# A change to a kernel

A Trainium2 kernel in Tile for eight cores. Each change is traced through the code before it is run; then its result is given, and at the end why.

## The inputs

From the reference program:

~~~python
kernel_name = 'mk_decoder_postln_d1_seqx_r8_ae8476'
~~~

The reference program's inputs, by name, type and shape, before any split over the cores:

~~~text
x: bfloat16 [16, 56, 128]
ctx_1024: bfloat16 [16, 1500, 128]
mask_1x1xSxS2_ff0: bfloat16 [1, 1, 56, 1500]
L0_attn_Wq: bfloat16 [128, 128]
L0_attn_bq: bfloat16 [128]
L0_attn_Wk: bfloat16 [128, 128]
L0_attn_bk: bfloat16 [128]
L0_attn_Wv: bfloat16 [128, 128]
L0_attn_bv: bfloat16 [128]
L0_attn_Wo: bfloat16 [128, 128]
L0_attn_bo: bfloat16 [128]
L0_attn_slopes: bfloat16 [16]
L0_xattn_Wq: bfloat16 [128, 128]
L0_xattn_bq: bfloat16 [128]
L0_xattn_Wk: bfloat16 [128, 128]
L0_xattn_bk: bfloat16 [128]
L0_xattn_Wv: bfloat16 [128, 128]
L0_xattn_bv: bfloat16 [128]
L0_xattn_Wo: bfloat16 [128, 128]
L0_xattn_bo: bfloat16 [128]
L0_ffn_shared_w1: bfloat16 [512, 128]
L0_ffn_shared_b1: bfloat16 [512]
L0_ffn_shared_w2: bfloat16 [128, 512]
L0_ffn_shared_b2: bfloat16 [128]
L0_ffn_router_w: bfloat16 [8, 128]
L0_ffn_router_b: bfloat16 [8]
L0_ffn_spec_w1: bfloat16 [8, 512, 128]
L0_ffn_spec_b1: bfloat16 [8, 512]
L0_ffn_spec_w2: bfloat16 [8, 128, 512]
L0_ffn_spec_b2: bfloat16 [8, 128]
~~~

## The kernel

This version passes the check below. Parts that the changes do not touch are left out, as marked.

~~~python
import math
import ml_dtypes
import numpy as np
import concourse.bass as bass
import concourse.tile as tile
from concourse import mybir
BF = mybir.dt.bfloat16
F32 = mybir.dt.float32
AF = mybir.ActivationFunctionType
ALU = mybir.AluOpType
AX = mybir.AxisListType
NB = 2
Q = 56
TOK = NB * Q
D = 128
KT = 12
KP = 125
SK = 1500
NE = 8
FF = 512
# ... lines 21 to 25 left out
    return {
        "x": (CORES, None, None),
        "ctx_1024": (CORES, None, None),
        "L0_ffn_spec_w1": (CORES, None, None),
        "L0_ffn_spec_w2": (CORES, None, None),
    }
def _tables():
    p = np.arange(128)
    own = ((p[:, None] % 64) // 8 == np.arange(8)[None, :]).astype(np.float32)
    kpos = np.zeros((128, 64), np.float32)
    lim = np.zeros((128, 2), np.float32)
    for base in (0, 64):
        kpos[base, :Q] = np.arange(Q) - (Q - 1)
        kpos[base + 1, :Q] = np.arange(Q)
        lim[base, 1] = 3e38
        lim[base + 1, 0] = -3e38
    m4 = ((p[:, None] % 32) // 8 == np.arange(4)[None, :]).astype(np.float32)
# ... lines 43 to 48 stand in the diff
    ins = {k: v[tuple(slice(None) for _ in v.shape)] for k, v in ins.items()}
    out = outs[0][:, :, :]
    bt_np = _tables()
    bt_d = nc.inline_tensor(bt_np, name="bt_tab")
    NBT = bt_np.shape[1]
    with (
        tc.sbuf_pool(name="cst", bufs=1) as cst,
        tc.sbuf_pool(name="wrk", bufs=1) as wrk,
        tc.sbuf_pool(name="prob", bufs=3) as prob,
        tc.manual_schedule(),
    ):
        psA_cm = tc.psum_pool(name="psA", bufs=1)
        psA = psA_cm.__enter__()
        def bank(slot, name, dtype=F32):
            return psA.tile([128, 512] if dtype == F32 else [128, 1024], dtype, name=name, tag=f"a{slot}", bufs=1)
        bt = cst.tile([128, NBT], BF, name="bt")
        x_sb = cst.tile([TOK, D], BF, name="x_sb")
        w1 = [cst.tile([128, D], BF, name=f"w1_{i}") for i in range(4)]
        w2 = [cst.tile([128, D], BF, name=f"w2_{i}") for i in range(4)]
        ctxT = [cst.tile([128, SK], BF, name=f"ctxT{b}") for b in range(NB)]
        ctxr = cst.tile([NB * REM, D], BF, name="ctxr")
        bcol = [cst.tile([128, 1], BF, name=f"bcol{i}") for i in range(6)]
        sl = cst.tile([128, 8], BF, name="sl")
        msk = cst.tile([2 * Q, SK // 2], BF, name="msk")
        mskt = cst.tile([128, 2 * KP], BF, name="mskt")
        rtw = cst.tile([NE, D], BF, name="rtw")
        shw1 = cst.tile([128, 4, D], BF, name="shw1")
        shw2 = cst.tile([128, FF], BF, name="shw2")
        spw1 = cst.tile([128, 4, D], BF, name="spw1")
        spw2 = cst.tile([128, FF], BF, name="spw2")
        zrow = cst.tile([128, 3, D], BF, name="zrow")
        b2m = cst.tile([128, D], BF, name="b2m")
        b1r = cst.tile([128, D], BF, name="b1r")
        ones = cst.tile([128, 32], BF, name="ones")
        one0 = cst.tile([128, TOK], BF, name="one0")
        epsc = cst.tile([128, 1], F32, name="epsc")
        mhalf = cst.tile([128, 1], F32, name="mhalf")
        xT = wrk.tile([128, NB, 64], BF, name="xT")
        v1 = wrk.tile([128, 16, NB, 9], BF, name="v1")
        combp = wrk.tile([128, 128], BF, name="combp")
        warmer = cst.tile([128, 512], BF, name="warmer")
        SP.dma_start(out=x_sb[:], in_=ins["x"].rearrange("b q d -> (b q) d"))
        ACT.dma_start(out=bt[:], in_=bt_d[:, :])
        SP.dma_start(out=w1[0][:], in_=ins["L0_attn_Wq"])
        ACT.dma_start(out=w1[1][:], in_=ins["L0_attn_Wk"])
        ACT.preload_act_table_set("natural_log_exp_and_others")
        SP.dma_start(out=w1[2][:], in_=ins["L0_attn_Wv"])
        SP.dma_start(out=w2[1][:], in_=ins["L0_xattn_Wk"])
        SP.dma_start_transpose(out=ctxT[0][:, :SK - REM], in_=ins["ctx_1024"][0, :SK - REM])
        ACT.dma_start(out=w1[3][:], in_=ins["L0_attn_Wo"])
        ACT.dma_start(out=w2[2][:], in_=ins["L0_xattn_Wv"])
        SP.dma_start(out=ctxr[:], in_=ins["ctx_1024"][:, SK - REM:])
        SP.dma_start(out=w2[0][:], in_=ins["L0_xattn_Wq"])
        for h in range(2):
            SP.dma_start(out=msk[Q * h:Q * h + Q], in_=ins["mask_1x1xSxS2_ff0"][0, 0, :, SK // 2 * h:SK // 2 * (h + 1)])
        SP.dma_start(out=spw1[:], in_=ins["L0_ffn_spec_w1"][0].rearrange("(c p) d -> p c d", c=4))
        SP.dma_start(out=spw2[:], in_=ins["L0_ffn_spec_w2"][0])
        SP.dma_start_transpose(out=ctxT[1][:, :SK - REM], in_=ins["ctx_1024"][1, :SK - REM])
        SP.dma_start(out=shw1[:], in_=ins["L0_ffn_shared_w1"].rearrange("(c p) d -> p c d", c=4))
        SP.dma_start(out=shw2[:], in_=ins["L0_ffn_shared_w2"])
        SP.dma_start(out=w2[3][:], in_=ins["L0_xattn_Wo"])
        for r in range(2):
            SP.dma_start(out=mskt[64 * r:64 * r + Q], in_=ins["mask_1x1xSxS2_ff0"][0, 0, :, SK - 2 * KP:])
        def bias_col(i, n):
            POOL.dma_start(out=bcol[i][:], in_=ins[n].unsqueeze(1))
        for r in range(2):
            POOL.dma_start(out=sl[64 * r:64 * r + 64, :],
                           in_=ins["L0_attn_slopes"][8 * r:8 * r + 8].unsqueeze(0).to_broadcast([64, 8]))
# ... lines 117 to 120 left out
        DVE.memset(zrow[:], 0.0)
        POOL.dma_start(out=zrow[0:1, 0], in_=ins["L0_attn_bo"].unsqueeze(0))
        slr = cst.tile([128, 8, Q], BF, name="slr")
        lim = bt[:, 200:202]
        POOL.tensor_scalar(out=slr[:], in0=sl[:].unsqueeze(2).to_broadcast([128, 8, Q]), scalar1=lim[:, 0:1],
# ... lines 126 to 129 left out
        DVE.memset(v1[:], 0.0)
        for b in range(NB):
            DVE.memset(v1[64 * b:64 * b + Q, :, b, 8:9], 1.0)
        DVE.memset(epsc[:], EPS)
        DVE.memset(one0[:], 0.0)
        DVE.memset(one0[0:1, :], 1.0)
        DVE.memset(b1r[:], 0.0)
        DVE.memset(b2m[:], 0.0)
        DVE.memset(combp[:], 0.0)
        DVE.memset(combp[:, 8:9], 1.0)
        DVE.memset(ones[:], 1.0)
        DVE.memset(mhalf[:], -0.5)
        DVE.memset(warmer[:], 0.0)
        POOL.dma_start(out=zrow[0:1, 1], in_=ins["L0_xattn_bo"].unsqueeze(0))
        POOL.dma_start(out=b2m[0:8], in_=ins["L0_ffn_spec_b2"])
        POOL.dma_start(out=b2m[8:9], in_=ins["L0_ffn_shared_b2"].unsqueeze(0))
        POOL.dma_start(out=zrow[0:1, 2, :NE], in_=ins["L0_ffn_router_b"].unsqueeze(0))
        POOL.dma_start(out=rtw[:], in_=ins["L0_ffn_router_w"])
        POOL.dma_start(out=b1r[0:4], in_=ins["L0_ffn_shared_b1"].rearrange("(c p) -> c p", c=4))
        POOL.dma_start(out=b1r[4:36], in_=ins["L0_ffn_spec_b1"].rearrange("e (c p) -> (e c) p", c=4))
        o = 0
        ident = bt[:, o:o + 128]; o += 128
        own8 = bt[:, o:o + 8]; o += 8
        kpos = bt[:, o:o + 64]; o += 64
        lim = bt[:, o:o + 2]; o += 2
        m4 = bt[:, o:o + 4]; o += 4
        eq = bt[:, o:o + Q]; o += Q
        def ln_stats(r, name):
            st = wrk.tile([TOK, 6], F32, name=name + "_st")
            mv = wrk.tile([TOK, 2], F32, name=name + "_mv")
            DVE.bn_stats(out=st[:], in_=r)
            DVE.bn_aggr(out=mv[:], in_=st[:])
            return mv
        def rstd_act(mv, name):
            rs = wrk.tile([TOK, 1], F32, name=name + "_rs")
            lv = wrk.tile([TOK, 1], F32, name=name + "_lv")
            ACT.activation(out=lv[:], in_=mv[:, 1:2], func=AF.Ln, bias=epsc[:TOK, 0:1])
            ACT.activation(out=rs[:], in_=lv[:], func=AF.Exp, scale=-0.5)
            return rs
        def rstd_pool(mv, name):
            rs = wrk.tile([TOK, 1], F32, name=name + "_rs")
            ve = wrk.tile([TOK, 1], F32, name=name + "_ve")
            DVE.tensor_scalar(out=ve[:], in0=mv[:, 1:2], scalar1=EPS, scalar2=None, op0=ALU.add)
            POOL.tensor_tensor(out=rs[:], in0=ve[:], in1=mhalf[:TOK], op=ALU.pow)
            return rs
        def normalise(mv, rs, r, o):
            DVE.tensor_scalar(out=o, in0=r, scalar1=mv[:, 0:1], scalar2=rs[:, 0:1], op0=ALU.subtract, op1=ALU.mult)
        def w_T(slot, w, name, evict):
            pt = bank(slot, name + "_p", BF)
# ... lines 179 to 186 left out
        def q_scale(qps, bias, name):
            qs = wrk.tile([128, TOK], BF, name=name + "_s")
            DVE.tensor_scalar(out=qs[:], in0=qps, scalar1=bias, scalar2=1.0 / math.sqrt(8.0), op0=ALU.add, op1=ALU.mult)
            return qs
        def q_block(qs, b, name):
            t = wrk.tile([128, 8, Q], BF, name=f"{name}_{b}")
            DVE.tensor_tensor(out=t[:], in0=qs[:, Q * b:Q * b + Q].unsqueeze(1).to_broadcast([128, 8, Q]),
                              in1=own[:], op=ALU.mult)
            return t
        def warm(slot, n, w=128):
            scratch = bank(slot, "scratch")
            for _ in range(n):
                PE.matmul(scratch[:, :w], ident, warmer[:, :w], start=True, stop=True)
        own = cst.tile([128, 8, Q], BF, name="own")
        k2 = [cst.tile([128, SK], BF, name=f"k2_{b}") for b in range(NB)]
        v2 = [cst.tile([KP, KT, D], BF, name=f"v2_{b}") for b in range(NB)]
        def keys(slot, b, h, evict):
            t = bank(slot, f"pk2_{b}{h}")
            PE.matmul(t[:, :500], wk2T, ctxT[b][:, 500 * h:500 * h + 500], start=True, stop=True)
            if evict == "act":
                ACT.activation(out=k2[b][:, 500 * h:500 * h + 500], in_=t[:, :500], func=AF.Identity, bias=bcol[3][:, 0:1])
            else:
                DVE.tensor_scalar(out=k2[b][:, 500 * h:500 * h + 500], in0=t[:, :500], scalar1=bcol[3][:, 0:1],
                                  scalar2=None, op0=ALU.add)
        def values_mm(b, h, t):
            for i in range(4):
                k = 4 * h + i
                PE.matmul(t[:KP, 128 * i:128 * i + 128], ctxT[b][:, KP * k:KP * k + KP], wv2T, start=True, stop=True)
        def values_out(b, h, t):
            DVE.tensor_copy(out=v2[b][:, 4 * h:4 * h + 4].rearrange("p t d -> p (t d)"), in_=t[:KP, :])
        px = bank(0, "px", BF)
        PE.transpose(px[:, :TOK], x_sb[:], ident[:TOK, :TOK])
        DVE.tensor_copy(out=xT[:, :, :Q], in_=px[:, :TOK].rearrange("p (b q) -> p b q", b=NB))
        wqT = w_T(1, w1[0], "wqT", by_dve)
        DVE.tensor_copy(out=own[:], in_=own8.unsqueeze(2).to_broadcast([128, 8, Q]))
        wkT = w_T(2, w1[1], "wkT", by_act)
        xTf = xT[:].rearrange("p b q -> p (b q)")
        pq = bank(4, "pq")
        PE.matmul(pq[:, :128], wqT, xTf, start=True, stop=True)
        pk = bank(5, "pk")
        PE.matmul(pk[:, :128], wkT, xTf, start=True, stop=True)
        kT = wrk.tile([128, NB, 64], BF, name="kT")
        qs1 = wrk.tile([128, NB, Q], BF, name="qs1")
        DVE.tensor_scalar(out=qs1[:], in0=pq[:, :128].rearrange("p (b q) -> p b q", b=NB)[:, :, :Q], scalar1=bcol[0][:, 0:1],
                          scalar2=1.0 / math.sqrt(8.0), op0=ALU.add, op1=ALU.mult)
        ACT.activation(out=kT[:].rearrange("p b q -> p (b q)"), in_=pk[:, :128], func=AF.Identity, bias=bcol[1][:, 0:1])
        qs1f = qs1[:].rearrange("p b q -> p (b q)")
        qb1 = [q_block(qs1f, b, "qb1") for b in range(NB)]
        wvT = w_T(3, w1[2], "wvT", by_act)
        s1 = [bank(6 + r, f"s1_{r}") for r in range(2)]
        def self_scores(b):
            for r in range(2):
                PE.matmul(s1[r][64 * b:64 * b + 64, :448], kT[64 * r:64 * r + 64, b],
                          qb1[b][64 * r:64 * r + 64].rearrange("p h q -> p (h q)"), start=True, stop=False)
        self_scores(0)
        pv = bank(0, "pv")
        PE.matmul(pv[:, :D], xTf, wvT, start=True, stop=True)
        self_scores(1)
        for r in range(2):
            for b in range(NB):
                PE.matmul(s1[r][64 * b:64 * b + 64, :448], kpos[64 * r:64 * r + 64, :],
                          slr[64 * r:64 * r + 64].rearrange("p h q -> p (h q)"), start=False, stop=True)
        for b in range(NB):
            DVE.tensor_copy(out=v1[64 * b:64 * b + Q, :, b, 0:8], in_=pv[64 * b:64 * b + Q, :D].rearrange("p (h d) -> p h d", d=8))
        p1 = wrk.tile([128, 2, 8, Q], BF, name="p1")
        for r in range(2):
            ACT.activation(out=p1[:, r].rearrange("p h q -> p (h q)"), in_=s1[r][:, :448], func=AF.Exp)
        wk2T = w_T(1, w2[1], "wk2T", by_dve)
        woT = w_T(2, w1[3], "woT", by_dve)
        prx = bank(3, "prx", BF)
        PE.transpose(prx[:, :NB * REM], ctxr[:], ident[:NB * REM, :NB * REM])
        for b in range(NB):
            DVE.tensor_copy(out=ctxT[b][:, SK - REM:], in_=prx[:, REM * b:REM * b + REM])
        wv2T = w_T(4, w2[2], "wv2T", by_dve)
        wq2T = w_T(0, w2[0], "wq2T", by_dve)
        pn = bank(5, "pn")
        for r in range(2):
            for h in range(8):
                e = 8 * r + h
                PE.matmul(pn[:Q, 18 * e:18 * e + 18], p1[:, r, h], v1[:, e].rearrange("p b n -> p (b n)"), start=True, stop=True)
        pn4 = pn[:Q, :288].rearrange("p (h b n) -> p h b n", h=16, b=NB)
        rd1 = wrk.tile([Q, 16, NB], F32, name="rd1")
        DVE.reciprocal(out=rd1[:], in_=pn4[:, :, :, 8])
        on1 = wrk.tile([Q, NB, 16, 8], BF, name="on1")
        DVE.tensor_tensor(out=on1[:].rearrange("p b h d -> p h b d"), in0=pn4[:, :, :, 0:8],
                          in1=rd1[:].unsqueeze(3).to_broadcast([Q, 16, NB, 8]), op=ALU.mult)
        keys(6, 0, 0, "act")
        keys(7, 0, 1, "act")
        pot = bank(2, "pot", BF)
        for b in range(NB):
            PE.transpose(pot[:, Q * b:Q * b + Q], on1[:, b].rearrange("p h d -> p (h d)"), ident[:Q, :Q])
        oT = wrk.tile([128, TOK], BF, name="oT")
        DVE.tensor_scalar(out=oT[:], in0=pot[:, :TOK], scalar1=bcol[2][:, 0:1], scalar2=None, op0=ALU.add)
        po1 = bank(3, "po1")
        PE.matmul(po1[:TOK, :D], ident[:TOK, :TOK], x_sb[:], start=True, stop=False)
        PE.matmul(po1[:TOK, :D], one0[:], zrow[:, 0], start=False, stop=False)
        keys(1, 0, 2, "act")
        PE.matmul(po1[:TOK, :D], oT[:], woT, start=False, stop=True)
        r1 = po1[:TOK, :D]
        mv1 = ln_stats(r1, "ln1")
        rs1 = rstd_act(mv1, "ln1")
        pm = bank(4, "pm", BF)
        for t in range(KT // 2):
            PE.transpose(pm[:KP, 128 * t:128 * t + 2 * Q], msk[:, KP * t:KP * t + KP], ident[:2 * Q, :2 * Q])
        em = cst.tile([KP, 2, KT // 2, Q], BF, name="em")
        ACT.activation(out=em[:].rearrange("p a t q -> p t a q"),
                       in_=pm[:KP, :768].rearrange("p (t c) -> p t c", t=KT // 2)[:, :, :2 * Q].rearrange("p t (a q) -> p t a q", a=2),
                       func=AF.Exp)
# ... lines 295 to 298 left out
        x1b = wrk.tile([TOK, D], BF, name="x1b")
        normalise(mv1, rs1, r1, x1b[:])
        px1 = bank(0, "px1", BF)
        PE.transpose(px1[:, :TOK], x1b[:], ident[:TOK, :TOK])
        x1T = wrk.tile([128, TOK], BF, name="x1T")
        DVE.tensor_copy(out=x1T[:], in_=px1[:, :TOK])
        keys(5, 1, 0, "act")
        pq2 = bank(1, "pq2")
        PE.matmul(pq2[:, :TOK], wq2T, x1T[:], start=True, stop=True)
        qs2 = q_scale(pq2[:, :TOK], bcol[4][:, 0:1], "qb2")
        qb2 = [q_block(qs2, 0, "qb2")]
        keys(0, 1, 1, "act")
        tv.append(bank(4, "pv2_2"))
        values_mm(0, 2, tv[2])
        warm(2, 3)
        values_out(0, 2, tv[2])
        x1 = wrk.tile([TOK, D], F32, name="x1")
        normalise(mv1, rs1, r1, x1[:])
# ... lines 317 to 322 stand in the diff
        NG = NB * 8
        probs, accs = {}, {}
        def scores(g):
            s2 = psX.tile([128, 3, 512], F32, name=f"s2_{g}", tag="sc", bufs=2)
            folded = g == NG - 1
            for k in range(3):
                u = 3 * g + k
                b, t, r = u // 24, (u % 24) // 2, u % 2
                if k == 0:
                    PE.matmul(s2[:, k, :256], ident, warmer[:, :256], start=True, stop=True)
                if folded:
                    PE.matmul(s2[:KP, k, :448], mskc[64 * r:64 * r + Q, KP * (t - KT + 2):KP * (t - KT + 2) + KP],
                              eqr[64 * r:64 * r + Q].rearrange("p h q -> p (h q)"), start=True, stop=False)
                PE.matmul(s2[:KP, k, :448], k2[b][64 * r:64 * r + 64, KP * t:KP * t + KP],
                          qb2[b][64 * r:64 * r + 64].rearrange("p h q -> p (h q)"), start=not folded, stop=True)
            p2 = prob.tile([KP, 3, 448], BF, name="p2", bufs=6)
            ACT.activation(out=p2[:], in_=s2[:KP, :, :448], func=AF.Exp)
            probs[g] = p2
        def masked(g):
# ... lines 342 to 344 left out
            p3 = prob.tile([KP, 3, 448], BF, name="p3", bufs=7)
            k = 0
            while k < 3:
# ... lines 348 to 350 left out
                DVE.tensor_tensor(out=p3[:, k:k + n].rearrange("p r (h q) -> p (r h) q", q=Q),
                                  in0=p2[:, k:k + n].rearrange("p r (h q) -> p (r h) q", q=Q),
                                  in1=em[:, t].unsqueeze(1).to_broadcast([KP, 8 * n, Q]), op=ALU.mult)
                k += n
            probs[g] = p3
        def pv_tile(b, t):
            if t == 0:
                accs[b] = psX.tile([128, 512], F32, name=f"a2_{b}", tag="sm", bufs=2)
            acc = accs[b]
            us = [24 * b + 2 * t + r for r in range(2)]
            ps = [probs[u // 3][:, u % 3] for u in us]
            for i in range(2):
                for g in range(4):
                    cs = slice((g % 2) * 224, (g % 2) * 224 + 224)
                    lhs = v2[b][:, t, 32 * g:32 * g + 32] if i == 0 else ones[:KP, :32]
                    PE.matmul(acc[32 * g:32 * g + 32, 224 * i:224 * i + 224], lhs, ps[g // 2][:, cs],
                              start=(t == 0 and i == 0), stop=(t == KT - 1), skip_group_check=True)
        own_w = cst.tile([128, 2 * FF], BF, name="own_w")
# ... lines 369 to 374 stand in the diff
        cc = cc_cm.__enter__()
        recv_w, recv_y = cc.sems
        late = {}
        def spare(name, dtype=F32):
            return psX.tile([128, 512] if dtype == F32 else [128, 1024], dtype, name=name, tag="sm", bufs=2)
        def expert_T(a, c2, dst, nm):
            pt = spare("pt_" + nm, BF)
            for c in range(4):
                PE.transpose(pt[:, 128 * c:128 * c + 128], a[:, c], ident)
                PE.transpose(pt[:, FF + 128 * c:FF + 128 * c + 128], c2[:, 128 * c:128 * c + 128], ident)
            DVE.tensor_copy(out=dst[:], in_=pt[:])
        def late_values(b, h):
            t = spare(f"pvl_{b}{h}")
            values_mm(b, h, t)
            values_out(b, h, t)
        def late_keys(b, h):
            t = spare(f"pkl_{b}{h}")
            PE.matmul(t[:, :500], wk2T, ctxT[b][:, 500 * h:500 * h + 500], start=True, stop=True)
            DVE.tensor_scalar(out=k2[b][:, 500 * h:500 * h + 500], in0=t[:, :500], scalar1=bcol[3][:, 0:1],
                              scalar2=None, op0=ALU.add)
        def small_weights():
            pt = spare("pt_w", BF)
            PE.transpose(pt[:, :NE], rtw[:], ident[:NE, :NE])
            PE.transpose(pt[:, 128:256], w2[3][:], ident)
            late["w"] = t = cst.tile([128, 256], BF, name="rt_wo2")
            DVE.tensor_copy(out=t[:, :NE], in_=pt[:, :NE])
            DVE.tensor_copy(out=t[:, 128:], in_=pt[:, 128:256])
            m4f = cst.tile([128, 4], F32, name="m4f")
            DVE.tensor_copy(out=m4f[:], in_=m4)
            late["wm"] = w2m = cst.tile([128, 4, D], BF, name="w2m")
            for j in range(4):
                POOL.tensor_scalar(out=w2m[:, j], in0=t[:, 128:], scalar1=m4f[:, j:j + 1], scalar2=1.0,
                                   op0=ALU.mult, op1=ALU.mult)
        bv2 = cst.tile([128, TOK], BF, name="bv2")
        POOL.tensor_copy(out=bv2[:], in_=bcol[5][:].to_broadcast([128, TOK]))
        eqr = cst.tile([128, 8, Q], BF, name="eqr")
# ... lines 411 to 416 stand in the diff
            elif g == 1:
                expert_T(spw1, spw2, own_w, "sp")
                late["inc_w"] = cc.remote_dma_broadcast_einops(all_w[:], own_w[:], remote_sem=recv_w,
                                                               repeat="R p f -> S p R f")
                for e in range(9):
                    POOL.tensor_copy(out=band[:, 4 * e:4 * e + 4],
                                     in_=ident[:, 4 * e:4 * e + 4].unsqueeze(2).to_broadcast([128, 4, TOK]))
            elif g == 2:
                qb2.append(q_block(qs2, 1, "qb2"))
            elif g in (3, 4, 5):
# ... lines 427 to 432 stand in the diff
                for r in range(2):
                    DVE.tensor_scalar(out=mskc[64 * r:64 * r + Q], in0=mskt[64 * r:64 * r + Q], scalar1=-3e38,
                                      scalar2=None, op0=ALU.max)
        rd2 = [wrk.tile([128, 224], F32, name=f"rd2_{b}") for b in range(NB)]
        def scale_rows(b):
            DVE.tensor_tensor(out=un2[:, :, b], in0=accs[b][:, 0:224].rearrange("p (j q) -> p j q", j=4),
                              in1=rd2[b][:].rearrange("p (j q) -> p j q", j=4), op=ALU.mult)
        scores(0)
        scores(1)
        for g in range(NG):
            if g + 2 < NG:
                scores(g + 2)
            after(g)
            if g == 0:
                masked(0)
            if g + 1 < NG:
                masked(g + 1)
            if g >= 2:
                lo = 3 * (g - 2) // 2
                for u in range(lo, 3 * (g - 1) // 2):
                    pv_tile(u // KT, u % KT)
            if 9 <= g < 13:
                c = g - 9
# ... lines 456 to 579 stand in the diff
~~~

## The check

Each version is built for the chip and then run in the instruction-level simulator with its race detector on. The run must end, and the outputs must be finite and agree with the reference within bounds. A version can fail by a data race, a semaphore race, a deadlock, NaN or inf, wrong values, a read of memory that it has not written, or a refusal by the build. The simulator fills memory that was never written with NaN and refuses most reads of bytes that still belong to an earlier tile. Tile gives a tile its slot at its first write; tiles of one tag take their slots in the order in which the code first writes them, while other ready work may be reordered; a deadlock over slots is found when the kernel is built. The race detector takes semaphore waits and drains, with what follows from them, as order. Queue order serves between TensorE's matmuls and transposes, except in the row-tile case below; on another engine it does not order a compute instruction's write after an earlier compute instruction's read, whatever the distance. It also counts as data races, when nothing orders them, two engines on one PSUM bank and 32-partition quadrant, reads included; two matmuls from different row tiles of one tiling mode into one bank and quadrant; and two Pool instructions in which different Q7 cores both read or both write the same 16 partitions, the cores being counted from each operand's start partition. A wait on an engine's compute instruction covers its earlier compute instructions. Most reads of SBUF or PSUM bytes last written under another tensor's name are refused, padding included.

## Change 1, to the kernel above

~~~diff
--- before.py
+++ after.py
@@ -43,6 +43,8 @@
     eq = (p[:, None] % 64 == np.arange(Q)[None, :]).astype(np.float32)
     bt = np.concatenate([np.eye(128, dtype=np.float32), own, kpos, lim, m4, eq], axis=1)
     return bt.astype(ml_dtypes.bfloat16)
+LO, HI = 1e-25, 1e20
+CHECKED = 2 * (2 * Q * (SK // 2) + 2 * 128 * 224 + Q * 32)
 def kernel(tc, ins, outs):
     nc = tc.nc
     PE, DVE, ACT, POOL, SP = nc.tensor, nc.vector, nc.scalar, nc.gpsimd, nc.sync
@@ -317,6 +319,118 @@
         for h in range(2):
             values_out(0, h, tv[h])
         psA_cm.__exit__(None, None, None)
+        def finish(r2, sfx, fast):
+            mv2 = ln_stats(r2, "ln2" + sfx)
+            rs2 = rstd_act(mv2, "ln2" + sfx)
+            ACT.preload_act_table(AF.Gelu_apprx_tanh)
+            psF_cm = tc.psum_pool(name="psF" + sfx, bufs=1, reuse_waits="tile" if fast else "pool")
+            psF = psF_cm.__enter__()
+            def small(name, dtype=F32):
+                return psF.tile([128, 512] if dtype == F32 else [128, 1024], dtype, name=name, tag="sm", bufs=2)
+            groups = [[0], [1, 2], [3, 4], [5, 6], [7], [8]]
+            hp = {}
+            def h_bias(k):
+                hp[k] = psF.tile([128, 2, 512], F32, name=f"ph{k}", tag="h", bufs=3)
+                for i, e in enumerate(groups[k]):
+                    PE.matmul(hp[k][:, i, :448], b1r[:], band[:, 4 * e:4 * e + 4].rearrange("p c t -> p (c t)"),
+                              start=True, stop=False, skip_group_check=True)
+            def weights(e):
+                return sh_w[:] if e == 0 else all_w[:, e - 1]
+            def expert_h(k):
+                n = len(groups[k])
+                for i, e in enumerate(groups[k]):
+                    for c in range(4):
+                        PE.matmul(hp[k][:, i, TOK * c:TOK * c + TOK], weights(e)[:, 128 * c:128 * c + 128], x2T[:, 0],
+                                  start=False, stop=(c == 3), skip_group_check=True)
+                hg = wrk.tile([128, 2, 4, TOK], BF, name="hg" + sfx, bufs=4)
+                ACT.activation(out=hg[:, :n].rearrange("p n c t -> p n (c t)"), in_=hp[k][:, :n, :448], func=AF.Gelu_apprx_tanh)
+                return hg
+            def expert_y(k, hg):
+                py = small(f"py{k}")
+                for i, e in enumerate(groups[k]):
+                    ys = py[:TOK, D * i:D * i + D]
+                    for c in range(4):
+                        PE.matmul(ys, hg[:, i, c], weights(e)[:, FF + 128 * c:FF + 128 * c + 128],
+                                  start=(c == 0), stop=(c == 3 and e > 0))
+                    if e == 0:
+                        PE.matmul(ys, combT[:], b2m[:], start=False, stop=True)
+                for i, e in enumerate(groups[k]):
+                    ys = py[:TOK, D * i:D * i + D]
+                    if e == 0:
+                        DVE.tensor_tensor(out=accm[:], in0=ys, in1=x2[:], op=ALU.add)
+                    else:
+                        DVE.scalar_tensor_tensor(out=accm[:], in0=ys, scalar=comb[:, e - 1:e], in1=accm[:],
+                                                 op0=ALU.mult, op1=ALU.add)
+            for k in range(3):
+                h_bias(k)
+            x2b = wrk.tile([TOK, D], BF, name="x2b" + sfx)
+            normalise(mv2, rs2, r2, x2b[:])
+            px2 = small("px2", BF)
+            PE.transpose(px2[:, :TOK], x2b[:], ident[:TOK, :TOK])
+            x2T = wrk.tile([128, 2, TOK], BF, name="x2T" + sfx)
+            DVE.tensor_copy(out=x2T[:, 0], in_=px2[:, :TOK])
+            x2 = wrk.tile([TOK, D], F32, name="x2" + sfx)
+            normalise(mv2, rs2, r2, x2[:])
+            x2l = wrk.tile([TOK, D], BF, name="x2l" + sfx)
+            DVE.tensor_tensor(out=x2l[:], in0=x2[:], in1=x2b[:], op=ALU.subtract)
+            hgs = {0: expert_h(0)}
+            if fast:
+                cc.wait_inc(recv_w, late["inc_w"], acquire=[all_w[:]])
+            px3 = small("px3", BF)
+            PE.transpose(px3[:, :TOK], x2l[:], ident[:TOK, :TOK])
+            DVE.tensor_copy(out=x2T[:, 1], in_=px3[:, :TOK])
+            hgs[1] = expert_h(1)
+            plg = small("plg")
+            PE.matmul(plg[:TOK, :NE], one0[:], zrow[:, 2, :NE], start=True, stop=False)
+            for i in range(2):
+                PE.matmul(plg[:TOK, :NE], x2T[:, i], rtT, start=False, stop=(i == 1))
+            lg = wrk.tile([TOK, NE], F32, name="lg" + sfx)
+            DVE.tensor_copy(out=lg[:], in_=plg[:TOK, :NE])
+            top = wrk.tile([TOK, 8], F32, name="top" + sfx)
+            DVE.max(out=top[:], in_=lg[:])
+            hm = wrk.tile([TOK, 1], F32, name="hm" + sfx)
+            DVE.tensor_scalar(out=hm[:], in0=top[:, 0:1], scalar1=top[:, 1:2], scalar2=-0.5, op0=ALU.add, op1=ALU.mult)
+            th = wrk.tile([TOK, NE], F32, name="th" + sfx)
+            ACT.activation(out=th[:], in_=lg[:], func=AF.Tanh, bias=hm[:, 0:1])
+            DVE.memset(top[:, 2:8], 3e38)
+            rep = wrk.tile([TOK, NE], F32, name="rep" + sfx)
+            DVE.match_replace(out=rep[:], in_to_replace=top[:], in_values=lg[:], imm_value=3e38)
+            selm = wrk.tile([TOK, NE], F32, name="selm" + sfx)
+            DVE.tensor_scalar(out=selm[:], in0=rep[:], scalar1=3e38, scalar2=0.5, op0=ALU.is_equal, op1=ALU.mult)
+            comb = wrk.tile([TOK, NE], F32, name="comb" + sfx)
+            DVE.scalar_tensor_tensor(out=comb[:], in0=th[:], scalar=1.0, in1=selm[:], op0=ALU.add, op1=ALU.mult)
+            DVE.tensor_copy(out=combp[:TOK, 0:NE], in_=comb[:])
+            hgs[2] = expert_h(2)
+            h_bias(3)
+            pct = small("pct", BF)
+            PE.transpose(pct[:, :TOK], combp[:TOK], ident[:TOK, :TOK])
+            combT = wrk.tile([128, TOK], BF, name="combT" + sfx)
+            DVE.tensor_copy(out=combT[:], in_=pct[:, :TOK])
+            accm = wrk.tile([TOK, D], F32, name="accm" + sfx)
+            hgs[3] = expert_h(3)
+            expert_y(0, hgs[0])
+            expert_y(1, hgs[1])
+            h_bias(4)
+            hgs[4] = expert_h(4)
+            expert_y(2, hgs[2])
+            h_bias(5)
+            hgs[5] = expert_h(5)
+            flag = check_sum(small("pflag")) if fast else None
+            for k in range(3, 6):
+                expert_y(k, hgs[k])
+            mv3 = ln_stats(accm[:], "ln3" + sfx)
+            rs3 = rstd_pool(mv3, "ln3" + sfx)
+            normalise(mv3, rs3, accm[:], yb[:])
+            psF_cm.__exit__(None, None, None)
+            return flag
+        def project(po, xb, xl, un, ready):
+            PE.matmul(po[:TOK, :D], one0[:], zrow[:, 1], start=True, stop=False)
+            PE.matmul(po[:TOK, :D], bv2[:], wo2T, start=False, stop=False)
+            for t in (xb, xl):
+                PE.matmul(po[:TOK, :D], ident[:TOK, :TOK], t[:], start=False, stop=False)
+            ready()
+            for j in range(4):
+                PE.matmul(po[:TOK, :D], un[:, j].rearrange("p b q -> p (b q)"), w2m[:, j], start=False, stop=(j == 3))
         psX_cm = tc.psum_pool(name="psX", bufs=1, reuse_waits="tile")
         psX = psX_cm.__enter__()
         un2 = wrk.tile([128, 4, NB, Q], BF, name="un2")
@@ -369,6 +483,7 @@
         sh_w = cst.tile([128, 2 * FF], BF, name="sh_w")
         all_w = cst.tile([128, NE, 2 * FF], BF, name="all_w")
         ally = wrk.tile([TOK, 8, D], BF, name="ally")
+        yb = wrk.tile([TOK, D], BF, name="yb")
         DVE.tensor_copy(out=all_w[0:1, 0, 0:1], in_=ctxT[0][0:1, 0:1])
         DVE.tensor_copy(out=all_w[0:1, 0, 0:1], in_=ctxT[1][0:1, 0:1])
         cc_cm = tc.collective(replica_groups=GROUPS, shared_outs=[all_w[:], ally[:]], sems=2)
@@ -411,6 +526,30 @@
         POOL.tensor_copy(out=eqr[:], in_=eq.unsqueeze(1).to_broadcast([128, 8, Q]))
         band = cst.tile([128, 36, TOK], BF, name="band")
         mskc = cst.tile([128, 2 * KP], BF, name="mskc")
+        good = [wrk.tile([128, w], BF, name=f"good{i}") for i, w in enumerate((SK // 2, 224, 224, 32))]
+        tmp = [wrk.tile([128, w], BF, name=f"tmp{i}") for i, w in enumerate((SK // 2, 224, 224, 32))]
+        def count(i, x, tests):
+            p, w = x.shape
+            g, a = good[i][:p, :w], tmp[i][:p, :w]
+            for k, (v, op) in enumerate(tests):
+                POOL.tensor_scalar(out=a if k else g, in0=x, scalar1=v, scalar2=1.0, op0=op, op1=ALU.mult)
+                if k:
+                    POOL.tensor_tensor(out=g, in0=g, in1=a, op=ALU.add)
+        def check_mask():
+            count(0, msk[:], ((20.0, ALU.is_le), (-40.0, ALU.is_ge), (-1000.0, ALU.is_le)))
+        def check_rows(i, rd):
+            count(i, rd, ((HI, ALU.is_le), (LO, ALU.is_ge)))
+        def check_sum(t):
+            h = SK // 4
+            ops = [(good[0][:2 * Q, :h], 2 * Q, h), (good[0][:2 * Q, h:], 2 * Q, h), (good[1][:], 128, 224),
+                   (good[2][:], 128, 224), (good[3][:Q], Q, 32)]
+            for i, (g, p, w) in enumerate(ops):
+                PE.matmul(t[:32, :w], ones[:p, :32], g, start=(i == 0), stop=(i == len(ops) - 1), skip_group_check=True)
+            tot = wrk.tile([1, 1], F32, name="tot")
+            DVE.tensor_reduce(out=tot[:], in_=t[0:1, :h], axis=AX.X, op=ALU.add)
+            flag = wrk.tile([1, 1], mybir.dt.int32, name="flag")
+            DVE.tensor_scalar(out=flag[:], in0=tot[:], scalar1=-1.0, scalar2=float(CHECKED), op0=ALU.mult, op1=ALU.add)
+            return flag
         def after(g):
             if g == 0:
                 late_keys(1, 2)
@@ -427,6 +566,11 @@
                 late_values(1, g - 3)
             elif g == 6:
                 small_weights()
+                x1l = wrk.tile([TOK, D], BF, name="x1l")
+                DVE.tensor_tensor(out=x1l[:], in0=x1[:], in1=x1b[:], op=ALU.subtract)
+                late["x1l"] = x1l
+                check_mask()
+                check_rows(3, rd1[:].rearrange("p h b -> p (h b)"))
             elif g == 7:
                 expert_T(shw1, shw2, sh_w, "sh")
             elif g == 12:
@@ -456,124 +600,160 @@
                 DVE.reciprocal(out=rd2[0][:, 56 * c:56 * c + 56], in_=accs[0][:, 224 + 56 * c:224 + 56 * c + 56])
                 if g == 12:
                     scale_rows(0)
+                    check_rows(1, rd2[0][:])
         for u in range(3 * (NG - 2) // 2, 3 * NG // 2):
             pv_tile(u // KT, u % KT)
         ld2 = wrk.tile([128, 224], F32, name="ld2")
         ACT.activation(out=ld2[:], in_=accs[1][:, 224:448], func=AF.Ln)
         ACT.activation(out=rd2[1][:], in_=ld2[:], func=AF.Exp, scale=-1.0)
-        scale_rows(1)
+        po2 = psX.tile([128, 512], F32, name="po2", tag="sm", bufs=2)
         wo2T, rtT, w2m = late["w"][:, 128:], late["w"][:, :NE], late["wm"]
-        inc_w = late["inc_w"]
-        po2 = psX.tile([128, 512], F32, name="po2", tag="sm", bufs=2)
-        PE.matmul(po2[:TOK, :D], one0[:], zrow[:, 1], start=True, stop=False)
-        PE.matmul(po2[:TOK, :D], bv2[:], wo2T, start=False, stop=False)
-        for j in range(4):
-            PE.matmul(po2[:TOK, :D], un2[:, j].rearrange("p b q -> p (b q)"), w2m[:, j], start=False, stop=(j == 3))
-        r2 = wrk.tile([TOK, D], F32, name="r2")
-        DVE.tensor_tensor(out=r2[:], in0=po2[:TOK, :D], in1=x1[:], op=ALU.add)
-        mv2 = ln_stats(r2[:], "ln2")
-        rs2 = rstd_act(mv2, "ln2")
-        ACT.preload_act_table(AF.Gelu_apprx_tanh)
+        project(po2, x1b, late["x1l"], un2, lambda: scale_rows(1))
+        check_rows(2, rd2[1][:])
         psX_cm.__exit__(None, None, None)
-        psF_cm = tc.psum_pool(name="psF", bufs=1, reuse_waits="tile")
-        psF = psF_cm.__enter__()
-        def small(name, dtype=F32):
-            return psF.tile([128, 512] if dtype == F32 else [128, 1024], dtype, name=name, tag="sm", bufs=2)
-        groups = [[0], [1, 2], [3, 4], [5, 6], [7], [8]]
-        hp = {}
-        def h_bias(k):
-            hp[k] = psF.tile([128, 2, 512], F32, name=f"ph{k}", tag="h", bufs=3)
-            for i, e in enumerate(groups[k]):
-                PE.matmul(hp[k][:, i, :448], b1r[:], band[:, 4 * e:4 * e + 4].rearrange("p c t -> p (c t)"),
-                          start=True, stop=False, skip_group_check=True)
-        def weights(e):
-            return sh_w[:] if e == 0 else all_w[:, e - 1]
-        def expert_h(k):
-            n = len(groups[k])
-            for i, e in enumerate(groups[k]):
-                for c in range(4):
-                    PE.matmul(hp[k][:, i, TOK * c:TOK * c + TOK], weights(e)[:, 128 * c:128 * c + 128], x2T[:, 0],
-                              start=False, stop=(c == 3), skip_group_check=True)
-            hg = wrk.tile([128, 2, 4, TOK], BF, name="hg", bufs=4)
-            ACT.activation(out=hg[:, :n].rearrange("p n c t -> p n (c t)"), in_=hp[k][:, :n, :448], func=AF.Gelu_apprx_tanh)
-            return hg
-        def expert_y(k, hg):
-            py = small(f"py{k}")
-            for i, e in enumerate(groups[k]):
-                ys = py[:TOK, D * i:D * i + D]
-                for c in range(4):
-                    PE.matmul(ys, hg[:, i, c], weights(e)[:, FF + 128 * c:FF + 128 * c + 128],
-                              start=(c == 0), stop=(c == 3 and e > 0))
-                if e == 0:
-                    PE.matmul(ys, combT[:], b2m[:], start=False, stop=True)
-            for i, e in enumerate(groups[k]):
-                ys = py[:TOK, D * i:D * i + D]
-                if e == 0:
-                    DVE.tensor_tensor(out=accm[:], in0=ys, in1=x2[:], op=ALU.add)
-                else:
-                    DVE.scalar_tensor_tensor(out=accm[:], in0=ys, scalar=comb[:, e - 1:e], in1=accm[:],
-                                             op0=ALU.mult, op1=ALU.add)
-        for k in range(3):
-            h_bias(k)
-        x2b = wrk.tile([TOK, D], BF, name="x2b")
-        normalise(mv2, rs2, r2[:], x2b[:])
-        px2 = small("px2", BF)
-        PE.transpose(px2[:, :TOK], x2b[:], ident[:TOK, :TOK])
-        x2T = wrk.tile([128, 2, TOK], BF, name="x2T")
-        DVE.tensor_copy(out=x2T[:, 0], in_=px2[:, :TOK])
-        x2 = wrk.tile([TOK, D], F32, name="x2")
-        normalise(mv2, rs2, r2[:], x2[:])
-        x2l = wrk.tile([TOK, D], BF, name="x2l")
-        DVE.tensor_tensor(out=x2l[:], in0=x2[:], in1=x2b[:], op=ALU.subtract)
-        hgs = {0: expert_h(0)}
-        cc.wait_inc(recv_w, inc_w, acquire=[all_w[:]])
-        px3 = small("px3", BF)
-        PE.transpose(px3[:, :TOK], x2l[:], ident[:TOK, :TOK])
-        DVE.tensor_copy(out=x2T[:, 1], in_=px3[:, :TOK])
-        hgs[1] = expert_h(1)
-        plg = small("plg")
-        PE.matmul(plg[:TOK, :NE], one0[:], zrow[:, 2, :NE], start=True, stop=False)
-        for i in range(2):
-            PE.matmul(plg[:TOK, :NE], x2T[:, i], rtT, start=False, stop=(i == 1))
-        lg = wrk.tile([TOK, NE], F32, name="lg")
-        DVE.tensor_copy(out=lg[:], in_=plg[:TOK, :NE])
-        top = wrk.tile([TOK, 8], F32, name="top")
-        DVE.max(out=top[:], in_=lg[:])
-        hm = wrk.tile([TOK, 1], F32, name="hm")
-        DVE.tensor_scalar(out=hm[:], in0=top[:, 0:1], scalar1=top[:, 1:2], scalar2=-0.5, op0=ALU.add, op1=ALU.mult)
-        th = wrk.tile([TOK, NE], F32, name="th")
-        ACT.activation(out=th[:], in_=lg[:], func=AF.Tanh, bias=hm[:, 0:1])
-        DVE.memset(top[:, 2:8], 3e38)
-        rep = wrk.tile([TOK, NE], F32, name="rep")
-        DVE.match_replace(out=rep[:], in_to_replace=top[:], in_values=lg[:], imm_value=3e38)
-        selm = wrk.tile([TOK, NE], F32, name="selm")
-        DVE.tensor_scalar(out=selm[:], in0=rep[:], scalar1=3e38, scalar2=0.5, op0=ALU.is_equal, op1=ALU.mult)
-        comb = wrk.tile([TOK, NE], F32, name="comb")
-        DVE.scalar_tensor_tensor(out=comb[:], in0=th[:], scalar=1.0, in1=selm[:], op0=ALU.add, op1=ALU.mult)
-        DVE.tensor_copy(out=combp[:TOK, 0:NE], in_=comb[:])
-        hgs[2] = expert_h(2)
-        h_bias(3)
-        pct = small("pct", BF)
-        PE.transpose(pct[:, :TOK], combp[:TOK], ident[:TOK, :TOK])
-        combT = wrk.tile([128, TOK], BF, name="combT")
-        DVE.tensor_copy(out=combT[:], in_=pct[:, :TOK])
-        accm = wrk.tile([TOK, D], F32, name="accm")
-        hgs[3] = expert_h(3)
-        expert_y(0, hgs[0])
-        expert_y(1, hgs[1])
-        h_bias(4)
-        hgs[4] = expert_h(4)
-        expert_y(2, hgs[2])
-        h_bias(5)
-        hgs[5] = expert_h(5)
-        for k in range(3, 6):
-            expert_y(k, hgs[k])
-        mv3 = ln_stats(accm[:], "ln3")
-        rs3 = rstd_pool(mv3, "ln3")
-        yb = wrk.tile([TOK, D], BF, name="yb")
-        normalise(mv3, rs3, accm[:], yb[:])
+        def with_maximum():
+            psB_cm = tc.psum_pool(name="psB", bufs=8)
+            psB = psB_cm.__enter__()
+            def pb(name, dtype=F32):
+                return psB.tile([128, 512] if dtype == F32 else [128, 1024], dtype, name=name, tag="b", bufs=8)
+            mskf = wrk.tile([128, SK], BF, name="mskf")
+            identf = wrk.tile([128, 128], F32, name="identf")
+            DVE.tensor_copy(out=identf[:], in_=ident)
+            rows = wrk.tile([128, 128], BF, name="rows")
+            DVE.memset(rows[:], 0.0)
+            shift = wrk.tile([128, NB, 896], BF, name="shift")
+            DVE.memset(shift[:], 0.0)
+            for r in range(2):
+                DVE.memset(rows[64 * r:64 * r + 3], 1.0)
+                SP.dma_start(out=mskf[64 * r:64 * r + Q], in_=ins["mask_1x1xSxS2_ff0"][0, 0])
+                DVE.tensor_scalar(out=mskf[64 * r:64 * r + Q], in0=mskf[64 * r:64 * r + Q], scalar1=-3e38,
+                                  scalar2=None, op0=ALU.max)
+            def set_shift(mx, p, parts, nm):
+                pt = [pb(f"pt{nm}{i}") for i in range(2)]
+                for j in range(7):
+                    PE.transpose(pt[j // 4][:, 128 * (j % 4):128 * (j % 4) + p], mx[:, 128 * j:128 * j + 128], identf[:p, :p])
+                for b, (lo, hi) in parts.items():
+                    m7 = wrk.tile([128, 7], F32, name=f"m7{nm}{b}")
+                    for i, n in ((0, 4), (1, 3)):
+                        DVE.tensor_reduce(out=m7[:, 4 * i:4 * i + n], axis=AX.X, op=ALU.max,
+                                          in_=pt[i][:, :].rearrange("p (j k) -> p j k", k=128)[:, :n, lo:hi])
+                    DVE.tensor_scalar(out=m7[:], in0=m7[:], scalar1=-1.0, scalar2=None, op0=ALU.mult)
+                    pieces = wrk.tile([128, 3, 7], BF, name=f"pieces{nm}{b}")
+                    for i in range(3):
+                        DVE.tensor_copy(out=pieces[:, i], in_=m7[:])
+                        if i < 2:
+                            DVE.tensor_tensor(out=m7[:], in0=m7[:], in1=pieces[:, i], op=ALU.subtract)
+                    pr = pb(f"pr{nm}{b}", BF)
+                    PE.transpose(pr[:21, :128], pieces[:].rearrange("p i j -> p (i j)"), ident)
+                    flat = wrk.tile([21, 128], BF, name=f"flat{nm}{b}")
+                    DVE.tensor_copy(out=flat[:], in_=pr[:21, :128])
+                    for r in range(2):
+                        for i in range(3):
+                            SP.dma_start(out=shift[64 * r + i:64 * r + i + 1, b].rearrange("o (j k) -> o j k", j=7),
+                                         in_=flat[7 * i:7 * i + 7].unsqueeze(0))
+            def self_f(name, last):
+                s = [pb(f"{name}{r}") for r in range(2)]
+                for r in range(2):
+                    for b in range(NB):
+                        PE.matmul(s[r][64 * b:64 * b + 64, :448], kT[64 * r:64 * r + 64, b],
+                                  qb1[b][64 * r:64 * r + 64].rearrange("p h q -> p (h q)"), start=True, stop=False)
+                        PE.matmul(s[r][64 * b:64 * b + 64, :448], kpos[64 * r:64 * r + 64, :],
+                                  slr[64 * r:64 * r + 64].rearrange("p h q -> p (h q)"), start=False, stop=not last)
+                        if last:
+                            PE.matmul(s[r][64 * b:64 * b + 64, :448], rows[64 * r:64 * r + 64, :64],
+                                      shift[64 * r:64 * r + 64, b, 448 * r:448 * r + 448], start=False, stop=True)
+                return s
+            s = self_f("sa", False)
+            mxs = wrk.tile([128, 2, 448], F32, name="mxs")
+            for r in range(2):
+                DVE.tensor_copy(out=mxs[:, r], in_=s[r][:, :448])
+            set_shift(mxs[:].rearrange("p r c -> p (r c)"), 128, {b: (64 * b, 64 * b + Q) for b in range(NB)}, "s")
+            s = self_f("sb", True)
+            pf = wrk.tile([128, 2, 8, Q], BF, name="pf")
+            for r in range(2):
+                ACT.activation(out=pf[:, r].rearrange("p h q -> p (h q)"), in_=s[r][:, :448], func=AF.Exp)
+            pn = pb("pnf")
+            for e in range(16):
+                PE.matmul(pn[:Q, 18 * e:18 * e + 18], pf[:, e // 8, e % 8], v1[:, e].rearrange("p b n -> p (b n)"),
+                          start=True, stop=True)
+            pn4 = pn[:Q, :288].rearrange("p (h b n) -> p h b n", h=16, b=NB)
+            rdf = wrk.tile([Q, 16, NB], F32, name="rdf")
+            DVE.reciprocal(out=rdf[:], in_=pn4[:, :, :, 8])
+            onf = wrk.tile([Q, NB, 16, 8], BF, name="onf")
+            DVE.tensor_tensor(out=onf[:].rearrange("p b h d -> p h b d"), in0=pn4[:, :, :, 0:8],
+                              in1=rdf[:].unsqueeze(3).to_broadcast([Q, 16, NB, 8]), op=ALU.mult)
+            pot = pb("potf", BF)
+            for b in range(NB):
+                PE.transpose(pot[:, Q * b:Q * b + Q], onf[:, b].rearrange("p h d -> p (h d)"), ident[:Q, :Q])
+            oTf = wrk.tile([128, TOK], BF, name="oTf")
+            DVE.tensor_scalar(out=oTf[:], in0=pot[:, :TOK], scalar1=bcol[2][:, 0:1], scalar2=None, op0=ALU.add)
+            po = pb("pof")
+            PE.matmul(po[:TOK, :D], ident[:TOK, :TOK], x_sb[:], start=True, stop=False)
+            PE.matmul(po[:TOK, :D], one0[:], zrow[:, 0], start=False, stop=False)
+            PE.matmul(po[:TOK, :D], oTf[:], woT, start=False, stop=True)
+            mv = ln_stats(po[:TOK, :D], "ln1f")
+            rs = rstd_act(mv, "ln1f")
+            xb, xl = (wrk.tile([TOK, D], BF, name=n) for n in ("x1bf", "x1lf"))
+            xf = wrk.tile([TOK, D], F32, name="x1f")
+            normalise(mv, rs, po[:TOK, :D], xb[:])
+            normalise(mv, rs, po[:TOK, :D], xf[:])
+            DVE.tensor_tensor(out=xl[:], in0=xf[:], in1=xb[:], op=ALU.subtract)
+            pxf = pb("pxf", BF)
+            PE.transpose(pxf[:, :TOK], xb[:], ident[:TOK, :TOK])
+            xTf = wrk.tile([128, TOK], BF, name="xTf")
+            DVE.tensor_copy(out=xTf[:], in_=pxf[:, :TOK])
+            pqf = pb("pqf")
+            PE.matmul(pqf[:, :TOK], wq2T, xTf[:], start=True, stop=True)
+            qsf = q_scale(pqf[:, :TOK], bcol[4][:, 0:1], "qf")
+            qbf = [q_block(qsf, b, "qbf") for b in range(NB)]
+            unf = wrk.tile([128, 4, NB, Q], BF, name="unf")
+            def cross_f(b, t, r, last):
+                s = pb(f"sc{b}{t}{r}{last}")
+                PE.matmul(s[:KP, :448], k2[b][64 * r:64 * r + 64, KP * t:KP * t + KP],
+                          qbf[b][64 * r:64 * r + 64].rearrange("p h q -> p (h q)"), start=True, stop=False)
+                PE.matmul(s[:KP, :448], mskf[64 * r:64 * r + Q, KP * t:KP * t + KP],
+                          eqr[64 * r:64 * r + Q].rearrange("p h q -> p (h q)"), start=False, stop=not last)
+                if last:
+                    PE.matmul(s[:KP, :448], rows[64 * r:64 * r + 64, :KP],
+                              shift[64 * r:64 * r + 64, b, 448 * r:448 * r + 448], start=False, stop=True)
+                return s
+            for b in range(NB):
+                mx = wrk.tile([KP, 2, 448], F32, name=f"mx{b}")
+                for t in range(KT):
+                    for r in range(2):
+                        s = cross_f(b, t, r, False)
+                        if t == 0:
+                            DVE.tensor_copy(out=mx[:, r], in_=s[:KP, :448])
+                        else:
+                            DVE.tensor_tensor(out=mx[:, r], in0=s[:KP, :448], in1=mx[:, r], op=ALU.max)
+                set_shift(mx[:].rearrange("p r c -> p (r c)"), KP, {b: (0, KP)}, "c")
+                acc = pb(f"accf{b}")
+                for t in range(KT):
+                    pc = prob.tile([KP, 2, 448], BF, name="pcf", bufs=2)
+                    for r in range(2):
+                        s = cross_f(b, t, r, True)
+                        ACT.activation(out=pc[:, r], in_=s[:KP, :448], func=AF.Exp)
+                    for i in range(2):
+                        for g in range(4):
+                            cs = slice((g % 2) * 224, (g % 2) * 224 + 224)
+                            lhs = v2[b][:, t, 32 * g:32 * g + 32] if i == 0 else ones[:KP, :32]
+                            PE.matmul(acc[32 * g:32 * g + 32, 224 * i:224 * i + 224], lhs, pc[:, g // 2, cs],
+                                      start=(t == 0 and i == 0), stop=(t == KT - 1), skip_group_check=True)
+                rdc = wrk.tile([128, 224], F32, name=f"rdc{b}")
+                DVE.reciprocal(out=rdc[:], in_=acc[:, 224:448])
+                DVE.tensor_tensor(out=unf[:, :, b], in0=acc[:, 0:224].rearrange("p (j q) -> p j q", j=4),
+                                  in1=rdc[:].rearrange("p (j q) -> p j q", j=4), op=ALU.mult)
+            po2f = pb("po2f")
+            project(po2f, xb, xl, unf, lambda: None)
+            r2f = wrk.tile([TOK, D], F32, name="r2f")
+            DVE.tensor_copy(out=r2f[:], in_=po2f[:TOK, :D])
+            psB_cm.__exit__(None, None, None)
+            finish(r2f[:], "_f", False)
+        flag = finish(po2[:TOK, :D], "", True)
+        bad = nc.values_load(flag[0:1, 0:1], min_val=0, max_val=CHECKED)
+        with tc.If(bad > 0):
+            with_maximum()
         inc_y = cc.remote_dma_broadcast_einops(ally[:], yb[:], remote_sem=recv_y, repeat="R p f -> S p R f")
         cc.wait_inc(recv_y, inc_y, acquire=[ally[:]])
         cc_cm.__exit__(None, None, None)
         SP.dma_start(out=out.rearrange("b q d -> (b q) d").rearrange("(r t) d -> t r d", r=8), in_=ally[:])
-        psF_cm.__exit__(None, None, None)
~~~

### Trace

**1. The diff, hunk by hunk.**
- Constants `LO`, `HI`, `CHECKED` are added.
- The tail becomes `finish(r2, sfx, fast)`, with a pool `psF` (tag `h`: 3 x 2 banks; tag `sm`: 2 x 1). `project` puts x1 into PSUM through identity matmuls of `x1b` and `x1l`.
- `yb` is allocated earlier.
- `good`, `tmp`, `count`, `check_*` add Pool counting and a PE sum, giving an int32 `flag`.
- `after(6)` writes `x1l` and counts the mask and `rd1`. At g = 12 `rd2[0]` is counted.
- The tail writes `po2` before `scale_rows(1)`, closes `psX`, calls `finish(po2[:TOK, :D], "", True)`, loads `flag`, and guards `with_maximum` with `tc.If`.

**2. The count.** Each good element scores 2: mask values pass `is_le 20` and one of `is_ge -40`, `is_le -1000`; row values pass `HI` and `LO`. Sizes: 112 x 750 = 84000, 2 x 128 x 224 = 57344, 56 x 32 = 1792, total 143136, doubled 286272 = `CHECKED`. `check_sum` splits 750 into 2 x 375; the first matmul has `start=True` and covers 375 columns, the rest (224, 224, 32) fall inside. `tensor_reduce` reads `t[0:1, :375]`, all written. Everything is an exact integer below 2^24, so `flag` is 0 when all is sound.

**3. Are the counts legal on Pool?** Operands `msk`, `rd1`, `rd2`, `good`, `tmp` lie in SBUF and start at partition 0, so core k keeps its own 16 partitions. `rd2[0]` has its last 56 columns written at g = 12 (c = 3), before `check_rows(1, ...)`. `rd1` is [56, 16, 2], read as [56, 32]. `msk` is filled on 112 rows. Values 0 to 3 are exact in bf16. Tile's access tracking orders `g` and `a`. Closed.

**4. `x1l` and `project`.** `x1` and `x1b` are written before `psX` opens; `x1l` is written at g = 6. `wo2T`, `rtT`, `w2m` are assigned before `project` is called. The group opens with `start=True` on `one0`/`zrow`, continues with `start=False`, and ends at j = 3. `x1b + x1l` restores x1 to about 16 bits. Values are fine.

**5. `po2` opened while `accs[1]` lives.** `scale_rows(1)` now runs inside `project`, so two `sm` tiles are live: `a2_1` and `po2`. Two slots exist, and `a2_0` has its last reader in `scale_rows(0)` at g = 12. No later spare is taken. It closes.

**6. Which slot holds `po2`?** Tag `sm` in order: `pkl_12` (g = 0), `pt_sp` (g = 1), `a2_0` (g = 2, u = 0), `pvl` at g = 3, 4, 5, `pt_w`, `pt_sh`, `a2_1` (at g = 10, lo = 12), `po2`. With alternation at the start, `pkl_12` has slot 0, `pt_sp` slot 1, `a2_0` slot 0. While `a2_0` lives, the spares reuse slot 1, then `a2_1` takes slot 1. `po2` takes `a2_0`'s slot 0. With `sc` on six banks first, slot 0 would be bank 6 and `a2_1` bank 7.

**7. Who reads `po2`, and when?** Before, `r2` was copied to SBUF before `psX_cm.__exit__`. Now `r2` is the PSUM slice itself, and every read follows the exit. `ln_stats(r2, ...)` reads it, `normalise(mv2, rs2, r2, x2b[:])` reads it, and `normalise(mv2, rs2, r2, x2[:])` reads it again. Between the last two stand `px2 = small("px2", BF)`, its transpose, and `DVE.tensor_copy(out=x2T[:, 0], in_=px2[:, :TOK])`. `psF` needs 6 + 2 = 8 banks, so some tile of `psF` must take `po2`'s bank.

**8. Does `h` take it?** If `psF` is laid out like `psX`, `h` has banks 0 to 5 and `sm` has 6 and 7. If `h` covered `po2`'s bank, `h_bias(0..2)`, issued before x2b on PE, would need `po2` free; the x2b transpose stands behind them on PE, so the same circle would follow through `x2T`. With `sm` on banks 6 and 7, `h` is harmless.

**9. Does `px2` take it?** `px2` is the first `sm` tile of `psF`. In slot 0 it lies on bank 6, `po2`'s bank. A tile's release depends on all its accessors, so the transpose into `px2` waits for the x2 `normalise`. That instruction follows the `x2T` copy on DVE under `tc.manual_schedule()`, and the copy waits for the transpose. The chain is PE `px2` -> DVE x2 -> DVE `x2T` copy -> PE `px2`: a cycle. If the release instead counted only accessors before the exit, the x2 read would find `px2`'s bytes. Were `px2` given bank 7, `px3` would take bank 6 after x2 is read, and all would run. The printed lines do not show the order in which `psF` hands out slots, nor whether access after a pool's exit is refused outright.

**10. The remaining places.** `pflag` takes an `sm` slot between `py2` and `py3`, with its reader right behind. `with_maximum` copies `r2f` into SBUF before `psB_cm.__exit__`, which avoids the hazard of step 7. Its `flat[7 * i:7 * i + 7].unsqueeze(0)` puts partitions in a later dim of a DMA; the Trainium skill's DMA page says this builds but mis-addresses. Whether the size-1 lead is dropped is not shown, and the branch is not entered when `flag` is 0. SBUF growth is a few tens of KiB against a kernel well below 208 KiB. `yb` is written by `finish` in either path, before the broadcast.

**11. Weighing.** The arithmetic, Pool counts and `po2` accumulation look sound. The weak place is `po2`, read after its pool closes and across the first write of `px2`. On the likely slot order this makes a circular wait between PE and DVE, which the build would find. Next come a stale or foreign read, and a plain refusal. A pass needs `px2` to land on the bank of `a2_1`. The forecast is a deadlock, with real doubt over the slot order.

Verdict before the run: it deadlocks (chance of passing: 41 in 100).

### Result

The version deadlocked.

~~~text
concourse.bass_interp.DeadlockException: Deadlock detected!
Core 0, ins I-856, BassTilePoolBoundary (release boundary of pool psX) from kernel.py::613 deadlocked waiting for instruction I-884, InstTensorScalarPtr from kernel.py::178 to complete in instruction I-856
Core 0, ins I-856, BassTilePoolBoundary (release boundary of pool psX) from kernel.py::613 deadlocked waiting for instruction I-2300, BassTileRelease from test.py::544 to start in instruction I-856
Core 0, ins I-866, BassTilePoolBoundary (alloc boundary of pool psF) from kernel.py::327 deadlocked waiting for instruction I-856, BassTilePoolBoundary (release boundary of pool psX) from kernel.py::613 to start in instruction I-866
Core 0, ins I-870, InstMatmult from kernel.py::335 deadlocked waiting for instruction I-866, BassTilePoolBoundary (alloc boundary of pool psF) from kernel.py::327 to complete in instruction I-870
Core 0, ins I-872, InstMatmult from kernel.py::335 deadlocked waiting for instruction I-866, BassTilePoolBoundary (alloc boundary of pool psF) from kernel.py::327 to complete in instruction I-872
Core 0, ins I-872, InstMatmult from kernel.py::335 deadlocked waiting for instruction I-870, InstMatmult from kernel.py::335 to start in instruction I-872
Core 0, ins I-873, InstMatmult from kernel.py::335 deadlocked waiting for instruction I-872, InstMatmult from kernel.py::335 to start in instruction I-873
Core 0, ins I-873, InstMatmult from kernel.py::335 deadlocked waiting for instruction I-870, InstMatmult fro
~~~

## Trying a fix

Step 7 names the reads of `po2` after the exit. I-856 (line 613) awaits I-884, a `normalise` (line 178), likely `x2`; I-866 (327) awaits I-856; the `h_bias` matmuls (335) await I-866. So the boundary closes step 9's circle, whatever the slots. The message is cut.

~~~diff
--- before.py
+++ after.py
@@ -611,4 +611,6 @@
         project(po2, x1b, late["x1l"], un2, lambda: scale_rows(1))
         check_rows(2, rd2[1][:])
+        r2 = wrk.tile([TOK, D], F32, name="r2")
+        DVE.tensor_copy(out=r2[:], in_=po2[:TOK, :D])
         psX_cm.__exit__(None, None, None)
         def with_maximum():
@@ -750,5 +752,5 @@
             psB_cm.__exit__(None, None, None)
             finish(r2f[:], "_f", False)
-        flag = finish(po2[:TOK, :D], "", True)
+        flag = finish(r2[:], "", True)
         bad = nc.values_load(flag[0:1, 0:1], min_val=0, max_val=CHECKED)
         with tc.If(bad > 0):
~~~

The copy becomes the last reader of `po2` and stands before the exit, so the boundary of `psX` no longer waits for work behind `psF`. The two `normalise` calls read `r2` in SBUF, at 512 bytes per partition, and fp32 values stay exact. `r2f` already follows this form. The remaining risk is a fault that the deadlock hid, chiefly in the `tc.If` arm with its partition-stepping `flat` DMA, or in the flag. Chance of passing: 77 in 100.

The patched version was refused by the build.

~~~text
ValueError: I-1112: neuron-cc cannot compile the DMA traced at kernel.py:654. Its source access pattern on flats0_1110 is [[1, 1], [56, 16], [1, 56]] ([step, count] in elements, after Bass reshaped it to match the other side), starting at element 0. Dim 0 has a step of 1, but dim 0 on SB visits partitions, which are 128 elements apart in this tensor. To stay inside one partition, make that partition dim 0 with a count of 1 and put the steps in later dims, for example tile[p : p + 1, :].rearrange("o (a b) -> o a b", b=...). To visit several partitions, step a multiple of 128 elements, or issue one DMA for each step of dim 0.
~~~

### A second try, on top of the first

The deadlock is no longer reported; a build refusal that it hid now shows, the one step 10 left open. The change brought it in. At line 654 I-1112 reads `flat[7 * i:7 * i + 7].unsqueeze(0)`, seven partitions moved to dim 1 behind a size-1 dim. To match the destination, 7 x 128 = 896 elements were reshaped to [[1, 1], [56, 16], [1, 56]]: dim 0 steps 1, where partitions of `flats0` lie 128 apart, so the pattern cannot name rows 7i to 7i + 6. The destination is one partition of 896 elements. A repair must keep a partition in dim 0 on each SBUF side. One DMA for each j, from row 7i + j to columns 128j to 128j + 127, does so. This one helper serves both the "s" and "c" calls, and no other printed local DMA has the slip.

~~~diff
--- before.py
+++ after.py
@@ -652,6 +652,7 @@
                     for r in range(2):
                         for i in range(3):
-                            SP.dma_start(out=shift[64 * r + i:64 * r + i + 1, b].rearrange("o (j k) -> o j k", j=7),
-                                         in_=flat[7 * i:7 * i + 7].unsqueeze(0))
+                            for j in range(7):
+                                SP.dma_start(out=shift[64 * r + i:64 * r + i + 1, b, 128 * j:128 * j + 128],
+                                             in_=flat[7 * i + j:7 * i + j + 1, :])
             def self_f(name, last):
                 s = [pb(f"{name}{r}") for r in range(2)]
~~~

Each source and destination is now one partition of 128 elements, the form that the message allows. The seven pieces cover columns 0 to 895 once, in the old order. The helper's DMAs grow from 24 to 168, still unrolled in the `tc.If` arm, with waits left to Tile. A further refusal or slot deadlock in that arm, or a wrong branch choice, remains possible; the printed slot and bank counts fit. Chance of passing: 77 in 100.

The patched version passed the check.

The pass confirms both repairs: the copy frees `po2` before the exit, and each `flat` DMA names one partition. It does not show that the `tc.If` arm was entered, and the patched version was not run on a chip. The patch cures both faults. It gives up reading `r2` straight from PSUM and costs 144 more DMAs. Moving both `normalise` calls before the exit, with the `ln_stats` and `rstd_act` that they need, should avoid the copy, but that was not run.

## Why change 1 failed

Two rules decide the case. By the first message, the allocation boundary of a pool that takes over an earlier pool's banks waits for that pool's release boundary, and that waits for its tiles' reads, even those placed after the exit; `reuse_waits="tile"` does not lift this. Before the change, `DVE.tensor_tensor(out=r2[:], ...)` filled an SBUF `r2` ahead of the exit, so no read of `po2` stood behind work in `psF`.

By the second message, dim 0 of an SBUF side of a DMA visits partitions, after any reshape to match the other side. Its step has to be a whole number of rows, and a count of 1 there reaches one partition only. The refused pattern did have a count of 1 in dim 0, but its step was 1 and its later dims ran over 896 elements, where one row of `flat` holds 128. The change introduced `flat` and its DMA, so nothing had protected these lines before.

On a chip. The build stops while the instructions are being ordered, so no program exists and nothing reaches a chip.

The trace in hindsight. The forecast was right. Step 7 decided it, with `po2` read after its pool's exit; step 9 traced the PE and DVE circle but closed it through a slot guess.

Step 8, "`h` is harmless", is false: the `h_bias` matmuls wait at the boundary of `psF`. Step 9, "Were `px2` given bank 7 ... all would run", and step 11, "A pass needs `px2` to land on the bank of `a2_1`", are false: the boundary stops `h_bias` before any `px2` slot matters.

The result settles step 9's doubt: access after the exit is not refused outright but delays the release. The sum 286272 recounts correctly.

Step 10 also pointed at the second fault, `flat[7 * i:7 * i + 7].unsqueeze(0)`. It expected a DMA that builds and mis-addresses, but the build refused it, whether or not the arm would be entered. The patched version issues one DMA per row instead.

To carry over. When a change replaces an SBUF copy of a PSUM result by the PSUM tile itself, check that its last read stands before the pool's exit, or at least does not depend, by data or by its place in its engine's queue, on any work in a later pool that takes over the first pool's banks, whichever of those banks that work itself uses. Check the DMAs of a guarded arm too: the build judges them even if the arm is never entered.
